# Graph network with degree-sorted edge records, a grouped scan, and attention layers

A Trainium2 kernel in raw Bass, and a series of changes to it. Each change is traced through the code, then its result is given.

The kernel ranks nodes by in-degree into tiles of 128, cuts each tile's edges into items of four ranks, and writes one 16-value record per node and item into the DRAM array `slots`. In the record loop the vector engine writes `index_of[:, j:j+1]` and columns 8 to 15 of `slot[:, j, :]`, gpsimd gathers columns 0 to 7 from `edge_rows`, and sync stores the record, over a ring of four slots ordered by `record_did`, `record_gathered[j]` and `record_stored[j]`. A scan then loads records for groups of five tiles into two buffers and gathers table rows for them. `project` transposes five tiles into PSUM banks 5 and 6, copies them to `hT` and multiplies them into banks 0 to 4, while `attention` runs over the ring of four. Every wait compares a running count, some of which begin from an initial credit.

## The inputs

The reference program's inputs, by name, type and shape:

~~~text
x: float32 [3125, 128]
src: int32 [50000]
dst: int32 [50000]
edge_weight1: float32 [50000, 1]
L1_gnn_W: float32 [128, 128]
L1_gnn_att_src: float32 [4, 32]
L1_gnn_att_dst: float32 [4, 32]
L1_gnn_bias: float32 [128]
L1_gnn_gamma: float32 [128]
L1_gnn_beta: float32 [128]
L2_gnn_W_in: float32 [128, 128]
L2_gnn_b_in: float32 [128]
L2_gnn_Wq: float32 [2, 128, 128]
L2_gnn_bq: float32 [2, 128]
L2_gnn_Wk: float32 [2, 128, 128]
L2_gnn_bk: float32 [2, 128]
L2_gnn_Wv: float32 [2, 128, 128]
L2_gnn_bv: float32 [2, 128]
L2_gnn_We: float32 [2, 1, 128]
L2_gnn_Wskip: float32 [2, 128, 128]
L2_gnn_bskip: float32 [2, 128]
L2_gnn_Wbeta: float32 [2, 384, 1]
L2_gnn_bn_gamma: float32 [2, 128]
L2_gnn_bn_beta: float32 [2, 128]
L3_gnn_Wn: float32 [128, 128]
L3_gnn_bn: float32 [128]
L3_gnn_WQ: float32 [4, 128, 128]
L3_gnn_bQ: float32 [4, 128]
L3_gnn_WK: float32 [4, 128, 128]
L3_gnn_bK: float32 [4, 128]
L3_gnn_WV: float32 [4, 128, 128]
L3_gnn_bV: float32 [4, 128]
L3_gnn_WO: float32 [4, 128, 128]
L3_gnn_bO: float32 [4, 128]
L3_gnn_ln_g: float32 [4, 128]
L3_gnn_ln_b: float32 [4, 128]
L3_gnn_Wout: float32 [128, 128]
L3_gnn_bout: float32 [128]
~~~

## The kernel

This version passes the check below. Parts that the changes do not touch are left out, as marked.

~~~python
from contextlib import ExitStack
import concourse.bass as bass
from concourse import mybir
ALU = mybir.AluOpType
ACT = mybir.ActivationFunctionType
X = mybir.AxisListType.X
F32 = mybir.dt.float32
I32 = mybir.dt.int32
BF16 = mybir.dt.bfloat16
U8 = mybir.dt.uint8
P = 128
D = 128
HEADS = 4
RANKS = 4
RING = 4
GROUP = 5
L1_LAYERS, L2_LAYERS, L3_LAYERS = 1, 2, 4
STEPS = 16
MASKED = 1e30
UNSET = -1e29
EPS_BALL = 1e-7
EPS_LN = 1e-5
SLOT = 16
NULL_KEY = 4095
class Count:
    def __init__(self, sem, base=0):
        self.sem, self.base, self.n = sem, base, 0
    def did(self, instruction, by=1):
        instruction.then_inc(self.sem, by)
        self.n += by
        return self.n
    def need(self, engine, mark):
        if isinstance(self.base, int) and self.base + mark == 0:
            return
        engine.wait_ge(self.sem, self.base + mark)
def spread(ap, axis, n):
    shape = list(ap.shape)
    return ap.unsqueeze(axis).to_broadcast(shape[:axis] + [n] + shape[axis:])
def program(nc, a, out):
    N = a["x"].shape[0]
    E = a["src"].shape[0]
    T = -(-N // P)
    NP = T * P
    LAST = N - (T - 1) * P
    GROUPS = T // GROUP
    EC = 8 * -(-E // (8 * P))
    EROWS = P * EC
    CHUNK = EC // 14
    IC = -(-(E // RANKS + T + E // (RANKS * P) + 3 * RING) // P)
    ITEMS = P * IC
    C = D // HEADS
    EF = E % EC
    EL = E // EC
    assert T % GROUP == 0 and EC % 14 == 0 and EL == P - 1 and NP < 4096 and E > RANKS
    with ExitStack() as ctx:
        def sb(name, shape, dt=F32):
            return ctx.enter_context(nc.sbuf_tensor(name, shape, dt))
        def sem(name):
            return ctx.enter_context(nc.semaphore(name))
        edge_rows = nc.dram_tensor("edge_rows", [EROWS, 2 * RANKS], F32).ap()
        key_row = nc.dram_tensor("key_row", [T, P], F32).ap()
        ranked = nc.dram_tensor("ranked", [NP, 4], I32).ap()
        tile_of_item = nc.dram_tensor("tile_of_item", [P, IC], U8).ap()
        group_of_step = nc.dram_tensor("group_of_step", [P, IC], U8).ap()
        step_items = nc.dram_tensor("step_items", [ITEMS, 8], I32).ap()
        slots = nc.dram_tensor("slots", [ITEMS, P, SLOT], F32).ap()
        row_width = [132, 132] + [256] * (L2_LAYERS + L3_LAYERS)
        tables = [nc.dram_tensor(f"table{n}", [NP, w], F32).ap() for n, w in enumerate(row_width)]
# ... lines 69 to 115 left out
        ps = ctx.enter_context(nc.psum_tensor("ps", [P, 8, 512], F32))
# ... lines 117 to 175 left out
        V, A, G, Q = nc.vector, nc.scalar, nc.gpsimd, nc.sync
# ... lines 177 to 203 left out
        with nc.Block() as block:
            @block.sync
            def _(sp):
                pool_did.need(sp, 3)
                params_in_now = [(src_e, a["src"]), (w_e, a["edge_weight1"].rearrange("e o -> (e o)"))]
                for dst, arr in params_in_now:
                    body = bass.AP(arr.tensor, arr.offset, [[EC, P - 1], [1, EC + RANKS]])
                    loaded.did(sp.dma_start(dst[0:P - 1, :], body), 16)
                    loaded.did(sp.dma_start(dst[P - 1:P, 0:EF], arr[EL * EC:E].rearrange("(o e) -> o e", o=1)), 16)
                arr = a["dst"]
                loaded.did(sp.dma_start(dst_e[0:P - 1, :], arr[0:EL * EC].rearrange("(p e) -> p e", e=EC)), 16)
                loaded.did(sp.dma_start(dst_e[P - 1:P, 0:EF], arr[EL * EC:E].rearrange("(o e) -> o e", o=1)), 16)
                for name, parts in weight_parts:
                    c = 0
                    for p in parts:
                        params_in.did(sp.dma_start(w[name][:, c:c + p.shape[1]], p), 16)
                        c += p.shape[1]
                for name, parts in vector_parts:
                    c = 0
                    for p in parts:
                        params_in.did(sp.dma_start(vec[name][:, c:c + p.shape[0]], p.partition_broadcast(P)), 16)
                        c += p.shape[0]
                loaded.need(sp, loaded.n)
            @block.gpsimd
            def _(pool):
                pool_did.did(G.memset(src_e, 0))
                pool_did.did(G.memset(w_e, 0.0))
                pool_did.did(G.memset(dst_e, NULL_KEY))
                pool_did.did(G.iota(iota_i[:, :], [[1, P]], 0, 0))
                pool_did.did(G.iota(part_i[:, :], [[0, 1]], 0, 1))
                pool_did.did(G.memset(onesf[:, :], 1.0))
            @block.vector
            def _(dve):
                pool_did.need(dve, 6)
                vec_op(V.tensor_copy(iota_f[:, :], iota_i[:, :]))
                vec_op(V.tensor_copy(iota_b[:, :], iota_i[:, :]))
                vec_op(V.tensor_copy(part_f[:, :], part_i[:, :]))
                vec_op(V.tensor_scalar(ident[:, :], iota_f[:, :], part_f[:, 0:1], None, ALU.is_equal))
                vec_op(V.tensor_scalar(below[:, :], iota_f[:, :], part_f[:, 0:1], None, ALU.is_gt))
                vec_op(V.tensor_scalar(part_f[:, 0:1], part_f[:, 0:1], float(LAST), None, ALU.is_lt))
                vec_op(V.tensor_scalar(valid[:, :], onesf[:, :], part_f[:, 0:1], None, ALU.mult))
                vec_op(V.memset(eps_ln[:, :], EPS_LN))
                vec_op(V.memset(zero_b, 0.0))
# ... lines 247 to 249 left out
        with nc.Block() as block:
            @block.vector
            def _(dve):
                vec_op(V.tensor_scalar(lo_i, dst_e, P - 1, None, ALU.bitwise_and))
                vec_op(V.tensor_scalar(hi_i, dst_e, 7, None, ALU.logical_shift_right))
                vec_op(V.tensor_copy(lo_b, lo_i))
                vec_op(V.tensor_copy(hi_b, hi_i))
                with dve.Fori(0, EC // CHUNK // 2) as q:
                    for b in range(2):
                        dve.wait_ge(hots_used, 2 * q + b + 1)
                        cols = bass.ds(q * (2 * CHUNK) + b * CHUNK, CHUNK)
                        V.tensor_tensor(lo_hot[b], spread(lo_b[:, cols], 2, P), spread(iota_b[:, :], 1, CHUNK),
                                        ALU.is_equal).then_inc(hots_ready, 1)
                        V.tensor_tensor(hi_hot[b], spread(hi_b[:, cols], 2, T), spread(iota_b[:, 0:T], 1, CHUNK),
                                        ALU.is_equal).then_inc(hots_ready, 1)
            @block.tensor
            def _(pe):
                nc.tensor.matmul(hist, zero_b, zero_b[:, 0:T], start=True, stop=False,
                                 skip_group_check=True).then_inc(hots_used, 2)
                with pe.Fori(0, EC // CHUNK // 2) as q:
                    for b in range(2):
                        pe.wait_ge(hots_ready, 4 * q + 2 * b + 2)
                        for c in range(CHUNK):
                            mm = nc.tensor.matmul(hist, lo_hot[b][:, c, :], hi_hot[b][:, c, :],
                                                  start=False, stop=False, skip_group_check=True)
                        mm.then_inc(hots_used, 1)
                tensor_did.did(nc.tensor.matmul(hist, zero_b, zero_b[:, 0:T], start=False, stop=True,
                                                skip_group_check=True))
            @block.gpsimd
            def _(pool):
                for k in range(RANKS):
                    pool_did.did(G.tensor_copy(ebs.bitcast(I32)[:, :, k], src_e[:, k:k + EC]))
                    pool_did.did(G.tensor_copy(ebs[:, :, RANKS + k], w_e[:, k:k + EC]))
            @block.sync
            def _(sp):
                pool_did.need(sp, pool_did.n)
                stored.did(sp.dma_start(edge_rows.rearrange("(p e) k -> p (e k)", p=P),
                                        ebs.rearrange("p e k -> p (e k)")), 16)
                stored.need(sp, stored.n)
# ... lines 289 to 295 left out
        with nc.Block() as block:
            @block.gpsimd
            def _(pool):
                pool_did.did(G.iota(n_i[:, :], [[P, T]], 0, 1))
            @block.vector
            def _(dve):
                vec_op(V.tensor_copy(cnt, hist))
                pool_did.need(dve, pool_did.n)
                vec_op(V.tensor_copy(n_rev, n_i[:, :]))
                vec_op(V.tensor_scalar(n_rev, n_rev, -1.0, 4095.0, ALU.mult, ALU.add))
                vec_op(V.tensor_scalar(key, cnt, 4095.0, 4096.0, ALU.min, ALU.mult))
                vec_op(V.tensor_tensor(key, key, n_rev, ALU.add))
            @block.tensor
            def _(pe):
                vector_did.need(pe, vector_did.n)
                nc.tensor.matmul(ps[:, 1, 0:T], below[:, :], cnt, start=True, stop=True)
                nc.tensor.matmul(ps[:, 2, 0:T], onesf[:, :], cnt, start=True, stop=True)
                tensor_did.did(nc.tensor.transpose(ps[0:T, 3, 0:P], key, ident[:, :]))
            @block.scalar
            def _(act):
                tensor_did.need(act, tensor_did.n)
                scalar_did.did(A.copy(keyT[:, :], ps[0:T, 3, 0:P]))
            @block.sync
            def _(sp):
                scalar_did.need(sp, scalar_did.n)
                stored.did(sp.dma_start(key_row, keyT[:, :]), 16)
                stored.need(sp, stored.n)
                loaded.did(sp.dma_start(flat(ta[:, :, :]), key_row.rearrange("t p -> (t p)").partition_broadcast(P)), 16)
                loaded.need(sp, loaded.n)
        with nc.Block() as block:
            @block.vector
            def _(dve):
                vec_op(V.tensor_copy(sm[:, 5, :], ps[:, 2, 0:T]))
                vec_op(V.tensor_tensor_scan(sm[:, 6, :], onesf[:, 0:T], sm[:, 5, :], 0.0, ALU.mult, ALU.add))
                vec_op(V.tensor_tensor(start, sm[:, 6, :], sm[:, 5, :], ALU.subtract))
                vec_op(V.tensor_tensor(start, start, ps[:, 1, 0:T], ALU.add))
                for t in range(T):
                    vec_op(V.tensor_scalar(flat(tb[:, :, :]), flat(ta[:, :, :]), key[:, t:t + 1], 0.0,
                                           ALU.is_gt, ALU.add, accum_out=pos[:, t:t + 1]))
                vec_op(V.tensor_copy(pos_i[:, :], pos))
                vec_op(V.tensor_copy(rec[:, :, 0], n_i[:, :]))
                vec_op(V.tensor_copy(rec[:, :, 1], start))
                vec_op(V.tensor_copy(rec[:, :, 2], cnt))
                vec_op(V.memset(rec[:, :, 3], 0))
            @block.gpsimd
            def _(pool):
                vector_did.need(pool, vector_did.n)
                for t in range(T):
                    scattered.did(G.indirect_dma_start(
                        out=ranked, out_offset=bass.IndirectOffsetOnAxis(ap=pos_i[:, t:t + 1], axis=0),
                        in_=rec[:, t, :], in_offset=None), 16)
            @block.sync
            def _(sp):
                scattered.need(sp, scattered.n)
                loaded.did(sp.dma_start(rec[:, :, :], ranked.rearrange("(t p) c -> p t c", p=P)), 16)
                loaded.need(sp, loaded.n)
        def vector_block(*steps):
            with nc.Block() as block:
                @block.vector
                def _(dve):
                    for step in steps:
                        vec_op(step())
        def load_and_wait(*copies):
            with nc.Block() as block:
                @block.sync
                def _(sp):
                    for dst, src in copies:
                        loaded.did(sp.dma_start(dst, src), 16)
                    loaded.need(sp, loaded.n)
        vector_block(
# ... lines 366 to 369 left out
            lambda: V.tensor_copy(left[:, :], rec[:, :, 2]))
        with nc.Block() as block:
            @block.tensor
            def _(pe):
                tensor_did.did(nc.tensor.transpose(ps[0:T, 0, 0:P], node_deg[:, :], ident[:, :]))
            @block.vector
            def _(dve):
                tensor_did.need(dve, tensor_did.n)
                vec_op(V.tensor_reduce(maxT[:, :], ps[0:T, 0, 0:P], X, ALU.max))
        with nc.Block() as block:
            @block.tensor
            def _(pe):
                tensor_did.did(nc.tensor.transpose(ps[0:1, 1, 0:T], maxT[:, :], ident[0:T, 0:T]))
            @block.vector
            def _(dve):
                tensor_did.need(dve, tensor_did.n)
                row = lambda k: n_blk[:, k, :]
                vec_op(V.tensor_scalar(row(0), ps[0:1, 1, 0:T], float(RANKS - 1), None, ALU.add))
                vec_op(V.tensor_copy(n_blk_i[:, 0, :], row(0)))
                vec_op(V.tensor_scalar(n_blk_i[:, 1, :], n_blk_i[:, 0, :], 2, None, ALU.arith_shift_right))
                vec_op(V.tensor_copy(row(0), n_blk_i[:, 1, :]))
                vec_op(V.tensor_tensor_scan(row(2), onesf[0:1, 0:T], row(0), 0.0, ALU.mult, ALU.add))
                vec_op(V.tensor_tensor(row(1), row(2), row(0), ALU.subtract))
                vec_op(V.memset(row(3), 0.0))
                vec_op(V.tensor_reduce(n_blk[:, 3, 0:GROUPS], row(0).rearrange("p (g k) -> p g k", k=GROUP), X, ALU.max))
                vec_op(V.tensor_tensor_scan(n_blk[:, 3, GROUPS:2 * GROUPS], onesf[0:1, 0:GROUPS],
                                            n_blk[:, 3, 0:GROUPS], 0.0, ALU.mult, ALU.add))
                vec_op(V.tensor_copy(n_blk_i[:, 0, 0:1], n_blk[:, 2, T - 1:T]))
                vec_op(V.tensor_scalar(n_blk_i[:, 0, 1:2], n_blk[:, 2, T - 1:T], float(RING - 1), None, ALU.add))
                vec_op(V.tensor_scalar(n_blk_i[:, 0, 2:3], n_blk[:, 3, 2 * GROUPS - 1:2 * GROUPS], 1.0, None, ALU.add))
                vec_op(V.tensor_scalar(counts[:, 0:1], n_blk_i[:, 0, 1:2], 2, None, ALU.arith_shift_right))
                vec_op(V.tensor_scalar(counts[:, 1:2], n_blk_i[:, 0, 0:1], 2, None, ALU.arith_shift_right))
                vec_op(V.tensor_scalar(counts[:, 0:1], counts[:, 0:1], 2.0, None, ALU.max))
                vec_op(V.tensor_scalar(counts[:, 1:2], counts[:, 1:2], 1.0, 2.0, ALU.add, ALU.max))
                vec_op(V.tensor_scalar(counts[:, 3:4], counts[:, 0:1], -1.0, None, ALU.add))
                vec_op(V.tensor_scalar(counts[:, 2:3], n_blk_i[:, 0, 2:3], 1, None, ALU.arith_shift_right))
            @block.gpsimd
            def _(pool):
                pool_did.did(G.iota(item_i[:, :], [[1, IC]], 0, IC))
                for t in range(T):
                    x_gathered.did(G.indirect_dma_start(
                        out=x_all[:, t, :], out_offset=None, in_=a["x"],
                        in_offset=bass.IndirectOffsetOnAxis(ap=x_id[:, t:t + 1], axis=0)), 16)
                x_gathered.need(pool, x_gathered.n)
        with nc.Block() as block:
            @block.tensor
            def _(pe):
                tensor_did.did(nc.tensor.matmul(ps[:, 2, 0:4 * T], onesf[0:1, :], n_blk[:, :, :].rearrange("p k t -> p (k t)"),
                                                start=True, stop=True))
            @block.vector
            def _(dve):
                tensor_did.need(dve, tensor_did.n)
# ... lines 422 to 454 left out
                vec_op(V.tensor_copy(step_off_i[:, :, 0:GROUP], off(1)))
            @block.sync
            def _(sp):
                vector_did.need(sp, vector_did.n)
                stored.did(sp.dma_start(tile_of_item, tile_u[:, :]), 16)
                stored.did(sp.dma_start(group_of_step, group_u[:, :]), 16)
                stored.did(sp.dma_start(step_items.rearrange("(p i) k -> p (i k)", p=P),
                                        step_off_i[:, :, :].rearrange("p i k -> p (i k)")), 16)
                stored.need(sp, stored.n)
                loaded.did(sp.dma_start(tile_row[:, :], tile_of_item.rearrange("(o p) i -> o (p i)", o=1)), 16)
                loaded.did(sp.dma_start(group_row, group_of_step.rearrange("(o p) i -> o (p i)", o=1)), 16)
                loaded.need(sp, loaded.n)
        index_of = sb("index_of", [P, RING], I32)
        with nc.Block() as block:
            @block.vector
            def _(dve):
                n = dve.value_load(counts[0:1, 1:2], min_val=2, max_val=ITEMS // RING - 2)
                with dve.Fori(0, n) as q:
                    for j in range(RING):
                        did = Count(record_did, q * (5 * RING) + 5 * j)
                        t = dve.value_load(tile_row[0:1, bass.ds(q * RING + j, 1)], min_val=0, max_val=T - 1)
                        dve.wait_ge(record_stored[j], q * 16)
                        dve.wait_ge(record_did, q * (5 * RING) + 5 * j)
                        node = node_start[:, bass.ds(t, 1)]
                        rest = left[:, bass.ds(t, 1)]
                        did.did(V.tensor_scalar(index_of[:, j:j + 1], node, float(E), None, ALU.min))
                        did.did(V.tensor_scalar(slot[:, j, 3 * RANKS:4 * RANKS], rank_f, rest, None, ALU.is_lt))
                        did.need(dve, 2)
                        did.did(V.tensor_scalar(node, node, float(RANKS), None, ALU.add))
                        did.did(V.tensor_scalar(rest, rest, -float(RANKS), None, ALU.add))
                        did.did(V.tensor_scalar(slot[:, j, 2 * RANKS:3 * RANKS], slot[:, j, 3 * RANKS:4 * RANKS],
                                                MASKED, -MASKED, ALU.mult, ALU.add))
            @block.gpsimd
            def _(pool):
                n = pool.value_load(counts[0:1, 1:2], min_val=2, max_val=ITEMS // RING - 2)
                with pool.Fori(0, n) as q:
                    for j in range(RING):
                        pool.wait_ge(record_did, q * (5 * RING) + 5 * j + 1)
                        pool.sem_inc(pool_go, 1)
                        G.indirect_dma_start(
                            out=slot[:, j, 0:2 * RANKS], out_offset=None, in_=edge_rows,
                            in_offset=bass.IndirectOffsetOnAxis(ap=index_of[:, j:j + 1], axis=0)
                        ).then_inc(record_gathered[j], 16)
            @block.sync
            def _(sp):
                n = sp.value_load(counts[0:1, 1:2], min_val=2, max_val=ITEMS // RING - 2)
                with sp.Fori(0, n) as q:
                    for j in range(RING):
                        sp.wait_ge(record_did, q * (5 * RING) + 5 * j + 5)
                        sp.wait_ge(record_gathered[j], q * 16 + 16)
                        sp.dma_start(slots[bass.ds(q * RING + j, 1), :, :].rearrange("o p k -> p (o k)"),
                                     slot[:, j, :]).then_inc(record_stored[j], 16)
                for j in range(RING):
                    sp.wait_ge(record_stored[j], n * 16)
                    sp.sem_inc(sync_go, 1)
        def copy_all(dst, src):
            vector_block(lambda: V.tensor_copy(dst, src))
        def layer_norm(dst, src, relu=False, gamma=None, beta=None):
            mean, var = sm[:, 0, :], sm[:, 1, :]
            vector_block(
                lambda: V.tensor_reduce(mean, src, X, ALU.add),
                lambda: V.tensor_scalar(mean, mean, 1.0 / D, None, ALU.mult),
                lambda: V.tensor_tensor(ta[:, :, :], src, spread(mean, 2, D), ALU.subtract),
                lambda: V.tensor_tensor(tb[:, :, :], ta[:, :, :], ta[:, :, :], ALU.mult),
                lambda: V.tensor_reduce(var, tb[:, :, :], X, ALU.add))
            with nc.Block() as block:
                @block.scalar
                def _(act):
                    scalar_did.did(A.activation(var, var, ACT.Sqrt, bias=eps_ln[:, 0:1], scale=1.0 / D))
                @block.vector
                def _(dve):
                    scalar_did.need(dve, scalar_did.n)
                    vec_op(V.reciprocal(var, var))
                    if gamma is None:
                        vec_op(V.tensor_tensor(dst, ta[:, :, :], spread(var, 2, D), ALU.mult))
                    else:
                        vec_op(V.tensor_tensor(ta[:, :, :], ta[:, :, :], spread(var, 2, D), ALU.mult))
                        vec_op(V.tensor_tensor(ta[:, :, :], ta[:, :, :], spread(gamma, 1, T), ALU.mult))
                        vec_op(V.tensor_tensor(dst, ta[:, :, :], spread(beta, 1, T), ALU.add))
                    if relu:
                        vec_op(V.tensor_scalar(flat(dst), flat(dst), 0.0, None, ALU.max))
        projections = [0]
        def project(src, weight, bias, dst_of, cols, table=None, width=0):
            base = projections[0] * T
            projections[0] += 1
            with nc.Block() as block:
                @block.scalar
                def _(act):
                    with act.Fori(0, T // GROUP) as q:
                        A.copy(htile[:, :, :].rearrange("p k d -> p (k d)"),
                               src[:, bass.ds(q * (GROUP * D), GROUP * D)]).then_inc(staged_tile, 1)
                        act.wait_ge(transposed, q + (base // GROUP + 1))
                        act.wait_ge(projected, q * GROUP + base)
                        hT_flat = hT[:, :, :].rearrange("p k d -> p (k d)")
                        A.copy(hT_flat[:, 0:4 * D], ps[:, 5, :])
                        A.copy(hT_flat[:, 4 * D:GROUP * D], ps[:, 6, 0:D]).then_inc(turned, 1)
                @block.tensor
                def _(pe):
                    with pe.Fori(0, T // GROUP) as q:
                        pe.wait_ge(staged_tile, q + (base // GROUP + 1))
                        for k in range(GROUP):
                            mm = nc.tensor.transpose(ps[:, 5 + k // 4, (k % 4) * D:(k % 4) * D + D], htile[:, k, :], ident[:, :])
                        mm.then_inc(transposed, 1)
                        pe.wait_ge(turned, q + (base // GROUP + 1))
                        for k in range(GROUP):
                            pe.wait_ge(evacuated, q * GROUP + (base + k + 1))
                            nc.tensor.matmul(ps[:, k, 0:cols], hT[:, k, :], weight, start=True,
                                             stop=True).then_inc(projected, 1)
                @block.vector
                def _(dve):
                    with dve.Fori(0, T // GROUP) as q:
                        for k in range(GROUP):
                            dve.wait_ge(projected, q * GROUP + (base + k + 1))
                            if bias is None:
                                V.tensor_scalar(dst_of(q * GROUP + k), ps[:, k, 0:cols], 1.0, None, ALU.mult
                                                ).then_inc(evacuated, 1)
                            else:
                                V.tensor_tensor(dst_of(q * GROUP + k), ps[:, k, 0:cols], bias, ALU.add
                                                ).then_inc(evacuated, 1)
                if table is not None:
                    @block.gpsimd
                    def _(pool):
                        for t in range(T):
                            pool.wait_ge(evacuated, base + GROUP + t + 1)
                            scattered.did(G.indirect_dma_start(
                                out=table, out_offset=bass.IndirectOffsetOnAxis(ap=node_id[:, t:t + 1], axis=0),
                                in_=stage[:, t * width:t * width + table.shape[1]], in_offset=None), 16)
                        scattered.need(pool, scattered.n)
        def scatter(table, width):
            with nc.Block() as block:
                @block.gpsimd
                def _(pool):
                    for t in range(T):
                        scattered.did(G.indirect_dma_start(
                            out=table, out_offset=bass.IndirectOffsetOnAxis(ap=node_id[:, t:t + 1], axis=0),
                            in_=stage[:, t * width:t * width + table.shape[1]], in_offset=None), 16)
                    scattered.need(pool, scattered.n)
        with nc.Block() as block:
            @block.vector
            def _(dve):
                V.sem_inc(ring_free, RING)
                V.sem_inc(scan_free, 2)
            @block.tensor
            def _(pe):
                nc.tensor.sem_inc(evacuated, GROUP)
        layer_norm(h_all[:, :, :], x_all[:, :, :], relu=True)
        TW = row_width[0]
        table_rows = stage[:, 0:T * TW].rearrange("p (t d) -> p t d", d=TW)
        u_all = stage[:, T * TW:T * TW + T * D]
        ring0 = stage[:, T * (TW + D):T * (TW + D) + 2 * RANKS * GROUP * TW].rearrange(
            "p (j r k d) -> p j r k d", j=2, r=RANKS, k=GROUP)
        slot0 = sb("slot0", [P, 2, GROUP, SLOT])
        y2_all = sb("y2_all", [P, T])
        state = sb("state", [P, GROUPS * 4 * GROUP])
        RG = RANKS * GROUP
        e_c, e_a, e_al, e_den, e_t, e_t2 = (sb(f"edge_{n}", [P, RG]) for n in ("c", "a", "al", "den", "t", "t2"))
        e_ac = sb("edge_ac", [P, RANKS, 2, GROUP])
        e_v = sb("edge_v", [P, RANKS, 4, GROUP])
        r_s = {n: sb("r_" + n, [P, GROUP]) for n in ("ts", "om", "rest", "hu", "xy", "den", "num", "ba")}
        r_t = sb("r_t", [P, 2, GROUP])
# ... lines 615 to 617 left out
        PRE, PER = 24, 26
# ... lines 619 to 627 left out
        with nc.Block() as block:
            @block.sync
            def _(sp):
                n = sp.value_load(counts[0:1, 2:3], min_val=1, max_val=ITEMS // 2 - 1)
                with sp.Fori(0, n) as q:
                    for j in range(2):
                        sp.wait_ge(scan_free, q * 2 + (j + 1))
                        sp.sem_inc(sync_go, 1)
                        for k in range(GROUP):
                            item = sp.value_load(step_items[bass.ds(q * 2 + j, 1), k:k + 1], min_val=0, max_val=ITEMS - 1)
                            sp.dma_start(slot0[:, j, k, :], slots[bass.ds(item, 1), :, :].rearrange("o p k -> p (o k)")
                                         ).then_inc(scan_slots_in[j], 16)
            @block.gpsimd
            def _(pool):
                n = pool.value_load(counts[0:1, 2:3], min_val=1, max_val=ITEMS // 2 - 1)
                with pool.Fori(0, n) as q:
                    for j in range(2):
                        pool.wait_ge(scan_slots_in[j], q * (16 * GROUP) + 16 * GROUP)
                        pool.sem_inc(pool_go, 1)
                        for r in range(RANKS):
                            for k in range(GROUP):
                                G.indirect_dma_start(
                                    out=ring0[:, j, r, k, :], out_offset=None, in_=tables[0],
                                    in_offset=bass.IndirectOffsetOnAxis(ap=slot0[:, j, k, r:r + 1].bitcast(I32), axis=0)
                                ).then_inc(scan_gathered[j], 16)
            @block.vector
            def _(dve):
                K = PRE + RANKS * PER
                n = dve.value_load(counts[0:1, 2:3], min_val=1, max_val=ITEMS // 2 - 1)
                with dve.Fori(0, n) as q:
                    for j in range(2):
                        base = dve.snap(q * (2 * K) + j * K)
                        did = Count(scan_did, base)
                        g = dve.value_load(group_row[0:1, bass.ds(q * 2 + j, 1)], min_val=0, max_val=GROUPS - 1)
                        h_g = flat(h_all[:, :, :])[:, bass.ds(g * (GROUP * D), GROUP * D)].rearrange("p (k d) -> p k d", k=GROUP)
                        u_g = u_all[:, bass.ds(g * (GROUP * D), GROUP * D)].rearrange("p (k d) -> p k d", k=GROUP)
                        y2 = y2_all[:, bass.ds(g * GROUP, GROUP)]
                        st = lambda a0, a1: state[:, bass.ds(g * (4 * GROUP) + a0 * GROUP, (a1 - a0) * GROUP)].rearrange(
                            "p (c k) -> p c k", k=GROUP)
                        st1 = lambda a0: state[:, bass.ds(g * (4 * GROUP) + a0 * GROUP, GROUP)]
                        rk = lambda t: t[:, :].rearrange("p (r k) -> p r k", k=GROUP)
                        src_h = ring0[:, j, :, :, 0:D]
                        x2 = ring0[:, j, :, :, D]
                        mask = slot0[:, j, :, 3 * RANKS:4 * RANKS].rearrange("p k r -> p r k")
                        tmp = flat(ta[:, :, :])[:, 0:RG * D].rearrange("p (r k d) -> p r k d", r=RANKS, k=GROUP)
                        y2r = spread(y2, 1, RANKS)
                        def op(ins, by=1):
                            did.need(dve, did.did(ins, by))
                        dve.wait_ge(scan_gathered[j], q * (16 * RG) + 16 * RG)
                        dve.wait_ge(scan_did, base)
                        op(V.tensor_tensor(tmp, src_h, spread(h_g, 1, RANKS), ALU.mult))
                        op(V.tensor_reduce(rk(e_c), tmp, X, ALU.add))
# ... lines 680 to 699 left out
                        for r in range(RANKS):
# ... lines 701 to 704 left out
                            R = {k: v[:, :] for k, v in r_s.items()}
# ... lines 706 to 736 left out
                        did.need(dve, did.n)
                        V.memset(r_t[:, 0, 0:1], 0.0).then_inc(scan_free, 1)
        by_g = lambda t3: t3.rearrange("p (g k) d -> p g k d", k=GROUP)
        gamma_g = state[:, :].rearrange("p (g c k) -> p g c k", c=4, k=GROUP)[:, :, 0, :]
        total_v = stage[:, 0:T * D].rearrange("p (t d) -> p t d", d=D)
        nrm, ratio, k1, k2, k3, k4, k5, k6 = (sm[:, n, :] for n in range(8))
        vector_block(
# ... lines 744 to 750 left out
            lambda: V.reciprocal(k4, k4))
        with nc.Block() as block:
            @block.scalar
            def _(act):
                scalar_did.did(A.activation(nrm, k6, ACT.Sqrt))
        norm_c = sm[:, 8, :]
# ... lines 757 to 762 left out
        vector_block(
# ... lines 764 to 772 left out
            lambda: V.tensor_tensor(k1, k1, k2, ALU.mult))
        with nc.Block() as block:
            @block.scalar
            def _(act):
                scalar_did.did(A.activation(k1, k1, ACT.Ln))
        vector_block(
# ... lines 779 to 782 left out
            lambda: V.tensor_tensor(k1, k1, k4, ALU.mult))
        with nc.Block() as block:
            @block.scalar
            def _(act):
                scalar_did.did(A.activation(k1, k1, ACT.Tanh))
        vector_block(
# ... lines 789 to 810 left out
        def attention(table, width, heads, kind, loads, att_dst=None):
            phase = phase_no[0]
            phase_no[0] += 1
            Ch = D // heads
            extra = 2 if kind == "weighted" else 1
            W = heads * (Ch + extra)
# ... lines 817 to 819 left out
            with nc.Block() as block:
                @block.sync
                def _(sp):
                    for dst, src in loads:
                        params_in.did(sp.dma_start(dst, src), 16)
                    params_in.need(sp, params_in.n)
                    n = sp.value_load(counts[0:1, 0:1], min_val=2, max_val=ITEMS // RING - 2)
                    before = sp.snap(n * phase)
                    with sp.Fori(0, n) as q:
                        for j in range(RING):
                            sp.wait_ge(ring_free, before * RING + q * RING + (j + 1))
                            sp.dma_start(slot[:, j, :], slots[bass.ds(q * RING + j, 1), :, :].rearrange("o p k -> p (o k)")
                                         ).then_inc(slot_loaded[j], 16)
                @block.gpsimd
                def _(pool):
                    n = pool.value_load(counts[0:1, 0:1], min_val=2, max_val=ITEMS // RING - 2)
                    before = pool.snap(n * phase)
                    with pool.Fori(0, n) as q:
                        for j in range(RING):
                            pool.wait_ge(slot_loaded[j], before * 16 + q * 16 + 16)
                            pool.sem_inc(pool_go, 1)
                            for r in range(RANKS):
                                G.indirect_dma_start(
                                    out=rows[:, j, r, 0:table.shape[1]], out_offset=None, in_=table,
                                    in_offset=bass.IndirectOffsetOnAxis(ap=slot[:, j, r:r + 1].bitcast(I32), axis=0)
                                ).then_inc(rows_gathered[j], 16)
                @block.scalar
                def _(act):
                    n = act.value_load(counts[0:1, 0:1], min_val=2, max_val=ITEMS // RING - 2)
                    before = act.snap(n * phase)
                    with act.Fori(0, n) as q:
                        for j in range(RING):
                            act.wait_ge(shifted, before * RING + q * RING + (j + 1))
                            weights = pv[:, j, :, 0:W].rearrange("p r (h c) -> p r h c", h=heads)[:, :, :, Ch]
                            A.activation(weights, dif[:, j, 0:RANKS, 0:heads], ACT.Exp)
                            A.activation(alpha[:, j, 0:heads], dif[:, j, RANKS, 0:heads], ACT.Exp).then_inc(exp_did, 1)
                @block.tensor
                def _(pe):
                    n = pe.value_load(counts[0:1, 0:1], min_val=2, max_val=ITEMS // RING - 2)
                    before = pe.snap(n * phase)
                    with pe.Fori(0, n) as q:
                        for j in range(RING):
                            pe.wait_ge(ring_free, before * RING + q * RING + (RING + j + 1))
                            for r in range(RANKS):
                                mm = nc.tensor.matmul(ps[:, j % 2, 0:W], ident[:, :], pv[:, j, r, 0:W],
                                                      start=(r == 0), stop=(r == RANKS - 1))
                            mm.then_inc(summed, 1)
                @block.vector
                def _(dve):
                    n = dve.value_load(counts[0:1, 0:1], min_val=2, max_val=ITEMS // RING - 2)
                    before = dve.snap(n * phase)
                    last = dve.value_load(counts[0:1, 3:4], min_val=1, max_val=ITEMS // RING - 3)
                    steps_before = dve.snap(n * (phase * RING * STEPS) + phase * 2 * STEPS)
                    def tile(i):
                        return dve.value_load(tile_row[0:1, bass.ds(i, 1)], min_val=0, max_val=T - 1)
                    def step(quad, k, new=True, old=True, older=True):
                        i = quad * RING + k
                        did = Count(step_did, dve.snap(steps_before + quad * (RING * STEPS) + (k + 1) * STEPS))
                        number = dve.snap(before * RING + quad * RING)
                        def op(ins):
                            did.need(dve, did.did(ins))
                        t = tile(i + 1) if new else None
                        t_old = tile(i - 1) if not new else None
                        dve.wait_ge(step_did, did.base)
                        jn, jo, jp = (k + 1) % RING, k % RING, (k - 1) % RING
                        S = s[:, :, 0:heads]
                        M = mx[:, 0:heads]
                        NM = new_max[:, 0:heads]
# ... lines 888 to 921 left out
                        if old:
# ... lines 923 to 927 left out
                            V.tensor_tensor(out4[:, :, :, 0:Ch], rows[:, jo, :, value0:value0 + D].rearrange("p r (h c) -> p r h c", h=heads),
                                            spread(out4[:, :, :, Ch], 3, Ch), ALU.mult).then_inc(ring_free, 1)
                        if new:
                            if kind == "weighted":
# ... lines 932 to 941 left out
                            dve.wait_ge(shifted, number + (k + 2))
                            V.tensor_tensor(state_m, NM, NM, ALU.max).then_inc(step_did, STEPS - did.n)
                        else:
                            V.memset(mx[:, 0:1], 0.0).then_inc(step_did, STEPS - did.n)
                    def first_step():
                        step(0, -1, old=False, older=False)
# ... lines 948 to 966 left out
        def node_sum(src):
            with nc.Block() as block:
                @block.tensor
                def _(pe):
                    nc.tensor.matmul(ps[:, 0, 0:D], onesf[:, :], src[:, 0, :], start=True, stop=False)
                    with pe.Fori(1, T - 1) as t:
                        nc.tensor.matmul(ps[:, 0, 0:D], onesf[:, :], flat(src)[:, bass.ds(t * D, D)], start=False, stop=False)
                    tensor_did.did(nc.tensor.matmul(ps[:, 0, 0:D], valid[:, :], src[:, T - 1, :], start=False, stop=True))
        layer_norm(h_all[:, :, :], x_all[:, :, :], relu=True)
        project(flat(h_all[:, :, :]), w["L1"][:, :], None, lambda t: stage[:, bass.ds(t * TW, D)], D)
# ... lines 977 to 1007 left out
        for l in range(L2_LAYERS):
# ... lines 1009 to 1023 left out
            vector_block(
# ... lines 1025 to 1036 left out
                lambda: V.tensor_tensor(gate, gate, gate2, ALU.add))
            with nc.Block() as block:
                @block.scalar
                def _(act):
                    scalar_did.did(A.activation(gate, gate, ACT.Exp, scale=-1.0))
            vector_block(
# ... lines 1043 to 1053 left out
            with nc.Block() as block:
                @block.scalar
                def _(act):
                    scalar_did.did(A.activation(col[:, 3, :], ps[:, 0, 0:D], ACT.Sqrt, bias=eps_ln[:, 0:1], scale=1.0 / N))
            vector_block(
# ... lines 1059 to 1084 left out
        with nc.Block() as block:
            @block.gpsimd
            def _(pool):
                for t in range(T):
                    rows_here = P if t < T - 1 else LAST
                    out_stored.did(G.indirect_dma_start(
                        out=out, out_offset=bass.IndirectOffsetOnAxis(ap=node_id[0:rows_here, t:t + 1], axis=0),
                        in_=x_all[0:rows_here, t, :], in_offset=None), 16)
                out_stored.need(pool, out_stored.n)
_INS = ["x", "src", "dst", "edge_weight1"] + [f"L1_gnn_{n}" for n in ("W", "att_src", "att_dst", "bias", "gamma", "beta")] + [
# ... lines 1095 to 1097 left out
def kernel(**inputs):
# ... lines 1099 to 1104 left out
    for name in _INS:
        arr = _np.ascontiguousarray(inputs[name])
        arrays[f"in_{name}"] = arr
        args[name] = nc.dram_tensor(f"in_{name}", arr.shape, _mybir.dt.from_np(arr.dtype), kind="ExternalInput").ap()
    shape = tuple(inputs["x"].shape)
    out = nc.dram_tensor("out_x", shape, _mybir.dt.float32, kind="ExternalOutput").ap()
# ... lines 1111 to 1114 left out
~~~

## The check

Each version is built for the chip and then run in the instruction-level simulator with its race detector on. The run must end, and the outputs must be finite and agree with the reference within bounds. A version can fail by a data race (a PSUM bank conflict among them), a semaphore race, a deadlock, NaN or inf, wrong values, a read of memory that it has not written, or a refusal by the build. The simulator fills memory that was never written with NaN and refuses most reads of bytes that still belong to an earlier tile.

## Change 1, to the kernel above

~~~diff
--- before.py
+++ after.py
@@ -489,7 +489,7 @@
                 n = pool.value_load(counts[0:1, 1:2], min_val=2, max_val=ITEMS // RING - 2)
                 with pool.Fori(0, n) as q:
                     for j in range(RING):
-                        pool.wait_ge(record_did, q * (5 * RING) + 5 * j + 1)
+                        pool.wait_ge(record_did, q * (5 * RING) + (5 * j + 2))
                         pool.sem_inc(pool_go, 1)
                         G.indirect_dma_start(
                             out=slot[:, j, 0:2 * RANKS], out_offset=None, in_=edge_rows,
~~~

The gpsimd loop that gathers from `edge_rows` now waits for two increments of `record_did` within each item instead of one. Two things are to be checked: whether the vector engine can supply the second increment without waiting for that same gather, and whether `index_of[:, j:j+1]` holds the current item's value for as long as the gather reads it.

Each item gives `record_did` five vector increments above `q * (5 * RING) + 5 * j`. The first belongs to the write of `index_of[:, j:j+1]`, the second to the write of `slot[:, j, 3 * RANKS:4 * RANKS]`. Two waits stand before them: one on `record_did` for earlier items, and `dve.wait_ge(record_stored[j], q * 16)`, which asks for the stores of trips 0 to q - 1 and for nothing in trip 0. `did.need(dve, 2)` comes only after both writes. The second increment therefore depends on no gather of the current item, and the gpsimd wait can be met.

The gather reads `index_of[:, j:j+1]` once the first two writes have completed. That column is next written in trip q + 1, behind `record_stored[j]` at `(q + 1) * 16`. Sync issues the store that raises it only after `sp.wait_ge(record_gathered[j], q * 16 + 16)`, the full count of this gather. The index holds its value through the read. The gathered columns 0 to 7 are apart from the vector engine's columns 8 to 15.

Verdict: it passes the check.

Result: the version passed the check.

## Change 2, on top of change 1

~~~diff
--- before.py
+++ after.py
@@ -468,6 +468,19 @@
         with nc.Block() as block:
             @block.vector
             def _(dve):
+                for first, credit in ((record_did, 1), (scan_did, 1), (step_did, 1), (ring_free, RING), (scan_free, 2)):
+                    V.sem_inc(first, credit)
+            @block.tensor
+            def _(pe):
+                nc.tensor.sem_inc(evacuated, GROUP)
+                nc.tensor.sem_inc(projected, 1)
+            @block.sync
+            def _(sp):
+                for j in range(RING):
+                    sp.sem_inc(record_stored[j], 16)
+        with nc.Block() as block:
+            @block.vector
+            def _(dve):
                 n = dve.value_load(counts[0:1, 1:2], min_val=2, max_val=ITEMS // RING - 2)
                 with dve.Fori(0, n) as q:
                     for j in range(RING):
@@ -505,7 +518,7 @@
                         sp.dma_start(slots[bass.ds(q * RING + j, 1), :, :].rearrange("o p k -> p (o k)"),
                                      slot[:, j, :]).then_inc(record_stored[j], 16)
                 for j in range(RING):
-                    sp.wait_ge(record_stored[j], n * 16)
+                    sp.wait_ge(record_stored[j], n * 16 + 16)
                     sp.sem_inc(sync_go, 1)
         def copy_all(dst, src):
             vector_block(lambda: V.tensor_copy(dst, src))
@@ -564,7 +577,7 @@
                 def _(dve):
                     with dve.Fori(0, T // GROUP) as q:
                         for k in range(GROUP):
-                            dve.wait_ge(projected, q * GROUP + (base + k + 1))
+                            dve.wait_ge(projected, q * GROUP + (base + k + 2))
                             if bias is None:
                                 V.tensor_scalar(dst_of(q * GROUP + k), ps[:, k, 0:cols], 1.0, None, ALU.mult
                                                 ).then_inc(evacuated, 1)
~~~

A new block before the record loop credits eight kinds of semaphore, the later crediting block stays, and two waits, on `record_stored` and `projected`, are raised. Two things are to be checked: whether sync's wait on `record_did` covers all five vector writes before `slot[:, j, :]` is stored, and whether the total credit on `ring_free` makes its waits in `attention` cover the use of the ring buffers.

`record_did` now starts at 1, and sync's wait stays at `q * (5 * RING) + 5 * j + 5`. For item 0 that is the credit plus four vector instructions, so the fifth write, to `slot[:, j, 2 * RANKS:3 * RANKS]`, is not covered.

`ring_free` receives `RING` in both crediting blocks, 8 in total. In `attention` the tensor engine's first wait asks for 5 and sync's second trip for 5 to 8, so both pass before any slot is freed. That lies after the record loop.

The credit is met earlier, in the vector stream of item 0. `did.need(dve, 2)` holds at 2: the credit plus the `index_of` write alone. The fifth instruction then reads `slot[:, j, 3 * RANKS:4 * RANKS]`, which the second writes, and no wait covers the second. The store comes later, since it also needs a whole gather. The Trainium skill's VectorE page measured that one intervening op removes such a stale read, and two stand here, so by that measurement this read breaks only the detector's rule; no wait orders the store after the fifth write, on a chip either.

Verdict: it fails with a data race.

Result: the version failed with a data race.

~~~text
RaceCondition: Single-core race (core 0)
READ(slot) without proper synchronization with prior op WRITE(slot) which is DVE instruction #133, but this READ is only synchronized with DVE instructions through #132.
Prior Instruction I-837 : DVE TensorScalarPtr out=[dt.float32@slot_set+12:[[64, 128], [1, 4]]] in=[dt.float32@iota_f_set:[[128, 128], [1, 4]], dt.float32@left_set:R[DVE_tmp_838][[25, 128], [1, 1]]] op0=AluOpType.is_lt reverse0=False op1=AluOpType.bypass reverse1=False apply_transpose=False is_tensor_scalar_addr=False is_scalar_tensor_tensor=False is_tensor_tensor_scan=False negate_second_output=False  update:S[record_did]++1
[cut]
~~~

## Change 3, to the kernel above

~~~diff
--- before.py
+++ after.py
@@ -589,14 +589,6 @@
                             out=table, out_offset=bass.IndirectOffsetOnAxis(ap=node_id[:, t:t + 1], axis=0),
                             in_=stage[:, t * width:t * width + table.shape[1]], in_offset=None), 16)
                     scattered.need(pool, scattered.n)
-        with nc.Block() as block:
-            @block.vector
-            def _(dve):
-                V.sem_inc(ring_free, RING)
-                V.sem_inc(scan_free, 2)
-            @block.tensor
-            def _(pe):
-                nc.tensor.sem_inc(evacuated, GROUP)
         layer_norm(h_all[:, :, :], x_all[:, :, :], relu=True)
         TW = row_width[0]
         table_rows = stage[:, 0:T * TW].rearrange("p (t d) -> p t d", d=TW)
~~~

The block that increments `ring_free` by `RING`, `scan_free` by 2 and `evacuated` by `GROUP` before the first `layer_norm` is removed. Two things are to be checked: whether the tensor engine's first wait on `evacuated` in `project` can be met before the vector engine has evacuated a tile, and whether sync's first wait on `scan_free` can be met before a scan step has ended.

In the first call of `project`, `base` is 0, and `pe.wait_ge(evacuated, q * GROUP + (base + k + 1))` asks for 1 before the first matmul. The vector engine's evacuation, which adds to `evacuated`, waits for `projected` to reach 1, and that increment sits on the same matmul. Without the credit of 5 neither can begin. The printed call of `project` stands below the scan block, though, so the scan is met first.

There sync begins with `sp.wait_ge(scan_free, q * 2 + (j + 1))`, which asks for 1 from a count of 0. Behind it stand the five loads into `slot0[:, j, k, :]`, 16 each. Gpsimd waits for `scan_slots_in[0]` to reach `16 * GROUP` = 80, so none of its 20 gathers is issued. The vector engine waits for `scan_gathered[0]` to reach `16 * RG` = 320. Its increment of `scan_free`, on `V.memset(r_t[:, 0, 0:1], 0.0)`, closes the step behind that wait. Sync needs the vector engine, the vector engine needs gpsimd, and gpsimd needs sync, so the circle is closed.

Verdict: it deadlocks.

Result: the version deadlocked.

~~~text
DeadlockException: Deadlock detected!
simulate(): machine quiescent with 5 timeline(s) still parked — deadlock:
  Core 0: DVE waits for PL, PL waits for SP, SP waits for DVE.
  The program has branches, so an instruction said to be still to come may never run.
  Core 0: DVE is stuck at I-1644 (RegisterAlu, just before kernel.py:670): scan_gathered0 (Sem127) is 0 and must be >= 320. PL I-1487 (DMACopy, kernel.py:641) would add 16, but comes 2 instructions after I-1484, where PL is stuck; 19 more instructions would add to it.
  Core 0: PL is stuck at I-1484 (EventSemaphore, just before kernel.py:641): scan_slots_in0 (Sem125) is 0 and must be >= 80. SP I-1258 (DMACopy, kernel.py:630) would add 16, but comes 8 instructions after I-1236, where SP is stuck; 4 more instructions would add to it.
[cut]
~~~

## Change 4, on top of change 1

~~~diff
--- before.py
+++ after.py
@@ -468,13 +468,26 @@
         with nc.Block() as block:
             @block.vector
             def _(dve):
+                for first, credit in ((record_did, 1), (scan_did, 1), (step_did, 1), (ring_free, RING), (scan_free, 2)):
+                    V.sem_inc(first, credit)
+            @block.tensor
+            def _(pe):
+                nc.tensor.sem_inc(evacuated, GROUP)
+                nc.tensor.sem_inc(projected, 1)
+            @block.sync
+            def _(sp):
+                for j in range(RING):
+                    sp.sem_inc(record_stored[j], 16)
+        with nc.Block() as block:
+            @block.vector
+            def _(dve):
                 n = dve.value_load(counts[0:1, 1:2], min_val=2, max_val=ITEMS // RING - 2)
                 with dve.Fori(0, n) as q:
                     for j in range(RING):
-                        did = Count(record_did, q * (5 * RING) + 5 * j)
+                        did = Count(record_did, q * (5 * RING) + (5 * j + 1))
                         t = dve.value_load(tile_row[0:1, bass.ds(q * RING + j, 1)], min_val=0, max_val=T - 1)
-                        dve.wait_ge(record_stored[j], q * 16)
-                        dve.wait_ge(record_did, q * (5 * RING) + 5 * j)
+                        dve.wait_ge(record_stored[j], q * 16 + 16)
+                        dve.wait_ge(record_did, q * (5 * RING) + (5 * j + 1))
                         node = node_start[:, bass.ds(t, 1)]
                         rest = left[:, bass.ds(t, 1)]
                         did.did(V.tensor_scalar(index_of[:, j:j + 1], node, float(E), None, ALU.min))
@@ -500,12 +513,12 @@
                 n = sp.value_load(counts[0:1, 1:2], min_val=2, max_val=ITEMS // RING - 2)
                 with sp.Fori(0, n) as q:
                     for j in range(RING):
-                        sp.wait_ge(record_did, q * (5 * RING) + 5 * j + 5)
+                        sp.wait_ge(record_did, q * (5 * RING) + (5 * j + 6))
                         sp.wait_ge(record_gathered[j], q * 16 + 16)
                         sp.dma_start(slots[bass.ds(q * RING + j, 1), :, :].rearrange("o p k -> p (o k)"),
                                      slot[:, j, :]).then_inc(record_stored[j], 16)
                 for j in range(RING):
-                    sp.wait_ge(record_stored[j], n * 16)
+                    sp.wait_ge(record_stored[j], n * 16 + 16)
                     sp.sem_inc(sync_go, 1)
         def copy_all(dst, src):
             vector_block(lambda: V.tensor_copy(dst, src))
@@ -544,7 +557,7 @@
                         A.copy(htile[:, :, :].rearrange("p k d -> p (k d)"),
                                src[:, bass.ds(q * (GROUP * D), GROUP * D)]).then_inc(staged_tile, 1)
                         act.wait_ge(transposed, q + (base // GROUP + 1))
-                        act.wait_ge(projected, q * GROUP + base)
+                        act.wait_ge(projected, q * GROUP + (base + 1))
                         hT_flat = hT[:, :, :].rearrange("p k d -> p (k d)")
                         A.copy(hT_flat[:, 0:4 * D], ps[:, 5, :])
                         A.copy(hT_flat[:, 4 * D:GROUP * D], ps[:, 6, 0:D]).then_inc(turned, 1)
@@ -564,7 +577,7 @@
                 def _(dve):
                     with dve.Fori(0, T // GROUP) as q:
                         for k in range(GROUP):
-                            dve.wait_ge(projected, q * GROUP + (base + k + 1))
+                            dve.wait_ge(projected, q * GROUP + (base + k + 2))
                             if bias is None:
                                 V.tensor_scalar(dst_of(q * GROUP + k), ps[:, k, 0:cols], 1.0, None, ALU.mult
                                                 ).then_inc(evacuated, 1)
@@ -589,14 +602,6 @@
                             out=table, out_offset=bass.IndirectOffsetOnAxis(ap=node_id[:, t:t + 1], axis=0),
                             in_=stage[:, t * width:t * width + table.shape[1]], in_offset=None), 16)
                     scattered.need(pool, scattered.n)
-        with nc.Block() as block:
-            @block.vector
-            def _(dve):
-                V.sem_inc(ring_free, RING)
-                V.sem_inc(scan_free, 2)
-            @block.tensor
-            def _(pe):
-                nc.tensor.sem_inc(evacuated, GROUP)
         layer_norm(h_all[:, :, :], x_all[:, :, :], relu=True)
         TW = row_width[0]
         table_rows = stage[:, 0:T * TW].rearrange("p (t d) -> p t d", d=TW)
@@ -656,7 +661,7 @@
                 n = dve.value_load(counts[0:1, 2:3], min_val=1, max_val=ITEMS // 2 - 1)
                 with dve.Fori(0, n) as q:
                     for j in range(2):
-                        base = dve.snap(q * (2 * K) + j * K)
+                        base = dve.snap(q * (2 * K) + (j * K + 1))
                         did = Count(scan_did, base)
                         g = dve.value_load(group_row[0:1, bass.ds(q * 2 + j, 1)], min_val=0, max_val=GROUPS - 1)
                         h_g = flat(h_all[:, :, :])[:, bass.ds(g * (GROUP * D), GROUP * D)].rearrange("p (k d) -> p k d", k=GROUP)
@@ -869,7 +874,7 @@
                     n = dve.value_load(counts[0:1, 0:1], min_val=2, max_val=ITEMS // RING - 2)
                     before = dve.snap(n * phase)
                     last = dve.value_load(counts[0:1, 3:4], min_val=1, max_val=ITEMS // RING - 3)
-                    steps_before = dve.snap(n * (phase * RING * STEPS) + phase * 2 * STEPS)
+                    steps_before = dve.snap(n * (phase * RING * STEPS) + (phase * 2 * STEPS + 1))
                     def tile(i):
                         return dve.value_load(tile_row[0:1, bass.ds(i, 1)], min_val=0, max_val=T - 1)
                     def step(quad, k, new=True, old=True, older=True):
~~~

The initial credits move ahead of the record loop, `record_did`, `scan_did`, `step_did`, `projected` and `record_stored` gain credits, and waits and bases are raised. Two things are to be checked: whether every wait on a newly credited semaphore, counting the gather's on `record_did`, is offset to match its credit, and whether `ring_free`, `scan_free` and `evacuated` hold the same credit as before at their first waits.

`record_did` starts at 1. The vector base `5 * j + 1` makes `did.need(dve, 2)` the credit plus two, and sync's `5 * j + 6` is the credit plus five. The gather's unchanged `5 * j + 2` is the credit plus one, the write of `index_of[:, j:j+1]`, which is the operand the gather reads. That write itself follows `record_stored[j]` at `q * 16 + 16`, the credit plus q stores, so columns 0 to 7 are free. The closing `n * 16 + 16` is the credit plus n stores. The scan's `base` and `steps_before` each gain 1, and both feed the waits and the `Count`. On `projected`, `base + 1` and `base + k + 2` are the credit plus `base` and `base + k + 1` matmuls.

The new block adds 4 to `ring_free`, 2 to `scan_free` and 5 to `evacuated`; the old block with the same amounts is gone. Between the two positions stand the record loop, whose waits name none of the three, and function definitions. The first waits find 4, 2 and 5, credited once.

Verdict: it passes the check.

Result: the version passed the check.

## Change 5, on top of change 4

~~~diff
--- before.py
+++ after.py
@@ -557,7 +557,7 @@
                         A.copy(htile[:, :, :].rearrange("p k d -> p (k d)"),
                                src[:, bass.ds(q * (GROUP * D), GROUP * D)]).then_inc(staged_tile, 1)
                         act.wait_ge(transposed, q + (base // GROUP + 1))
-                        act.wait_ge(projected, q * GROUP + (base + 1))
+                        act.wait_ge(projected, q * GROUP + base)
                         hT_flat = hT[:, :, :].rearrange("p k d -> p (k d)")
                         A.copy(hT_flat[:, 0:4 * D], ps[:, 5, :])
                         A.copy(hT_flat[:, 4 * D:GROUP * D], ps[:, 6, 0:D]).then_inc(turned, 1)
~~~

The scalar engine's wait on `projected` in `project` drops from `q * GROUP + (base + 1)` to `q * GROUP + base`, with the credit of 1 kept. Two things are to be checked: whether the preceding wait on `transposed` implies that all earlier matmuls have finished reading `hT`, and whether each copy into `hT` is ordered after the previous group's last matmul, across `project` calls too.

For each group the tensor engine issues five transposes, the last with `mm.then_inc(transposed, 1)`, and then five matmuls that read `hT[:, k, :]`. A call adds T / GROUP to `transposed`, so `act.wait_ge(transposed, q + (base // GROUP + 1))` passes only once the current group's last transpose has completed. The matmuls of all earlier groups and calls precede that transpose in the tensor stream. The Trainium skill's TensorE page states that a transpose is a MATMUL in transpose mode and that MATMULs start and complete in program order. Past this wait, every earlier matmul has finished with `hT`.

With the credit of 1, `q * GROUP + base` on `projected` counts one matmul fewer than the earlier ones: for q = 1 and `base` 0 it holds after four of five. The fifth precedes group 1's transposes, so the wait on `transposed` covers it. For q = 0 in a later call, the previous call's last matmul precedes this call's transposes in the same way. Both copies into `hT` stand behind that wait in the scalar stream, so they are ordered.

Verdict: it passes the check.

Result: the version passed the check.
